# A change to a kernel

A Trainium2 kernel in Tile for eight cores. Each change is traced through the code before it is run; then its result is given, and at the end why.

## The inputs

From the reference program:

~~~python
kernel_name = 'mk_vit_tower_postln_d1_tok_img768_r4_ef3a3f'
~~~

The reference program's inputs, by name, type and shape, before any split over the cores:

~~~text
x: bfloat16 [32, 3, 64, 64]
L0_tok_W: bfloat16 [192, 768]
L0_tok_b: bfloat16 [192]
L0_attn_in_proj_w: bfloat16 [4, 768, 192]
L0_attn_conv_w: bfloat16 [4, 384, 4]
L0_attn_conv_b: bfloat16 [4, 384]
L0_attn_x_proj_w: bfloat16 [4, 44, 384]
L0_attn_dt_proj_w: bfloat16 [4, 384, 12]
L0_attn_dt_proj_b: bfloat16 [4, 384]
L0_attn_A_log: bfloat16 [4, 384, 16]
L0_attn_D_param: bfloat16 [4, 384]
L0_attn_out_proj_w: bfloat16 [4, 192, 384]
L0_attn_ln_g: bfloat16 [4, 192]
L0_attn_ln_b: bfloat16 [4, 192]
L0_ffn_Wr: bfloat16 [8, 192]
L0_ffn_Wi: bfloat16 [8, 768, 192]
L0_ffn_bi: bfloat16 [8, 768]
L0_ffn_Wo: bfloat16 [8, 192, 768]
L0_ffn_bo: bfloat16 [8, 192]
~~~

## The kernel

This version passes the check below.

~~~python
import struct
import concourse.bass as bass
import concourse.tile as tile
from concourse import mybir
BF = mybir.dt.bfloat16
F32 = mybir.dt.float32
ACT = mybir.ActivationFunctionType
ALU = mybir.AluOpType
PSUM = bass.MemoryType.PSUM
L = 4
DM = 192
DI = 384
NST = 16
R = 12
NTOK = 64
NH = 2
TT = NTOK // NH
NS = TT // 16
GROUPS = [list(range(8))]
def input_shard_spec():
    ax = ("core_a", "core_b", "hbm")
    return {
        "x": (ax, None, None, None),
        "L0_ffn_Wi": (ax, None, None),
        "L0_ffn_bi": (ax, None),
        "L0_ffn_Wo": (ax, None, None),
    }
def kernel(tc, ins, outs):
    nc = tc.nc
    V, S, G, T = nc.vector, nc.scalar, nc.gpsimd, nc.tensor
    act = S.activation
    ins = {k: v[tuple(slice(None) for _ in v.shape)] for k, v in ins.items()}
    outs = [o[tuple(slice(None) for _ in o.shape)] for o in outs]
    from contextlib import ExitStack
    with ExitStack() as ctx:
        const = ctx.enter_context(tc.tile_pool(name="const", bufs=1))
        xr = const.tile([16, 3, 1024], BF, name="xr")
        tokw = const.tile([96, 2, 768], BF, name="tokw")
        inw = const.tile([128, 6, DM], BF, name="inw")
        outw = const.tile([96, 2, DI], BF, name="outw")
        convw = const.tile([128, L, 3, 4], BF, name="convw")
        xpw = const.tile([44, L, DI], BF, name="xpw")
        dtw = const.tile([128, L, 3, R], BF, name="dtw")
        dtb = const.tile([128, L, 3], BF, name="dtb")
        cb = const.tile([128, L, 3], BF, name="cb")
        alog = const.tile([128, L, 3, NST], BF, name="alog")
        dpar = const.tile([128, L, 3], BF, name="dpar")
        lng = const.tile([96, L, 2], BF, name="lng")
        lnb = const.tile([96, L, 2], BF, name="lnb")
        rows = const.tile([1, DM], BF, name="rows")
        my_in = const.tile([128, 3, DM], BF, name="my_in")
        my_out = const.tile([96, 2, DI], BF, name="my_out")
        wi = const.tile([128, 6, DM], BF, name="wi")
        wo = const.tile([96, 2, 768], BF, name="wo")
        wr = const.tile([8, DM], BF, name="wr")
        bo = const.tile([8, DM], BF, name="bo")
        wiT = const.tile([128, 2, 768], BF, name="wiT")
        def ld(out, in_, q=nc.sync):
            q.dma_start(out=out, in_=in_)
        for b in range(4):
            ld(xr[b * 4:(b + 1) * 4], ins["x"][b].rearrange("c (h y) w -> h c (y w)", y=16))
        ld(tokw[:], ins["L0_tok_W"].rearrange("(c p) f -> p c f", p=96))
        ld(convw[:], ins["L0_attn_conv_w"].rearrange("l (p c) k -> p l c k", p=128))
        ld(dpar[:], ins["L0_attn_D_param"].rearrange("l (p c) -> p l c", p=128))
        ld(inw[:].rearrange("p (s c) h -> p s c h", s=2), ins["L0_attn_in_proj_w"][0].rearrange("(s p c) h -> p s c h", p=128, s=2))
        ld(dtw[:], ins["L0_attn_dt_proj_w"].rearrange("l (p c) r -> p l c r", p=128))
        xps = ins["L0_attn_x_proj_w"].rearrange("l e i -> e l i")
        ld(xpw[32:44], xps[0:12])
        ld(rows[:, 0:DM], ins["L0_tok_b"].unsqueeze(0))
        ld(cb[:], ins["L0_attn_conv_b"].rearrange("l (p c) -> p l c", p=128))
        ld(dtb[:], ins["L0_attn_dt_proj_b"].rearrange("l (p c) -> p l c", p=128))
        ld(xpw[0:32], xps[12:44])
        pid = nc.sync.partition_id()
        ld(my_in[:], ins["L0_attn_in_proj_w"].rearrange("l (s p c) h -> (l s) p c h", p=128, s=2)[bass.ds(pid, 1)].rearrange("o p c h -> (o p) c h"))
        ld(alog[:], ins["L0_attn_A_log"].rearrange("l (p c) n -> p l c n", p=128))
        for c in range(2):
            ld(lnb[:, :, c], ins["L0_attn_ln_b"].rearrange("l (c p) -> c p l", p=96)[c])
        ld(outw[:], ins["L0_attn_out_proj_w"][0].rearrange("(c p) i -> p c i", p=96))
        for c in range(2):
            ld(lng[:, :, c], ins["L0_attn_ln_g"].rearrange("l (c p) -> c p l", p=96)[c])
        ld(my_out[:], ins["L0_attn_out_proj_w"].rearrange("l (s p) i -> l p s i", p=96)[bass.ds(pid // 2, 1)].rearrange("o p s i -> (o p) s i"))
        ld(wi[:], ins["L0_ffn_Wi"][0].rearrange("(p f) h -> p f h", p=128))
        ld(wo[:], ins["L0_ffn_Wo"][0].rearrange("(c p) f -> p c f", p=96))
        ld(wr[:], ins["L0_ffn_Wr"])
        ld(bo[:], ins["L0_ffn_bo"])
        EN = mybir.EngineType
        ctx.enter_context(tc.manual_schedule(engines={EN.PE, EN.Activation, EN.DVE, EN.Pool}))
        S.preload_act_table_set("natural_log_exp_and_others")
        hsend = [const.tile([97, 2, TT], BF, name=f"hsend{h}") for h in range(NH)]
        hall = [const.tile([128, 8, 2, TT], BF, name=f"hall{h}") for h in range(NH)]
        identf = const.tile([128, 128], F32, name="identf")
        ident = const.tile([128, 128], BF, name="ident")
        G.memset(identf[:], 0.0)
        G.affine_select(out=identf[:], in_=identf[:], compare_op=ALU.not_equal, fill=1.0, base=0,
                        pattern=[[-1, 128]], channel_multiplier=1)
        V.tensor_copy(ident[:], identf[:])
        ones = const.tile([1, NTOK], BF, name="ones")
        V.memset(ones[:], 1.0)
        nmean = const.tile([96, DM], BF, name="nmean")
        V.memset(nmean[:], -1.0 / DM)
        ones97 = const.tile([97, 96], BF, name="ones97")
        V.memset(ones97[:], 1.0)
        onesf = const.tile([96, 96], F32, name="onesf")
        V.memset(onesf[:], 1.0)
        eps = const.tile([128, 1], F32, name="eps")
        V.memset(eps[:], 1e-5)
        e_hi = struct.unpack("f", struct.pack("I", struct.unpack("I", struct.pack("f", DM * 1e-5))[0] & 0xFFFF0000))[0]
        e_lo = DM * 1e-5 - e_hi
        xpad, dA, dblS, sqt = [], [], [], []
        for h in range(NH):
            xp_ = const.tile([128, 3, NS, 19], BF, name=f"xpad{h}")
            V.memset(xp_[:], 0.0)
            xpad.append(xp_)
            da_ = const.tile([128, 3, NST, NS, 16], F32, name=f"dA{h}")
            G.memset(da_[:, :, :, :, 0], 0.0)
            dA.append(da_)
            dblS.append(const.tile([32, TT], BF, name=f"dblS{h}"))
            sq_ = const.tile([97, 2, TT], BF, name=f"sqt{h}")
            V.memset(sq_[96:97, 0], e_hi)
            V.memset(sq_[96:97, 1], e_lo)
            sqt.append(sq_)
        for h in range(NH):
            G.memset(hsend[h][96:97], 1.0)
            G.memset(hall[h][96:128], 0.0)
        G.memset(wiT[96:128], 0.0)
        ld(wiT[96:97, 0, :].rearrange("o (f p) -> o f p", f=6), ins["L0_ffn_bi"].rearrange("o (p f) -> o f p", p=128))
        tokT = const.tile([128, 6, DM], BF, name="tokT")
        pT = const.tile([128, 6, NTOK], BF, name="pT")
        inwT = const.tile([96, 2, 768], BF, name="inwT")
        outC = const.tile([128, 3, DM], BF, name="outC")
        xpwT = const.tile([128, L, 3, 32], BF, name="xpwT")
        dtwT = const.tile([44, L, 3, 128], BF, name="dtwT")
        wcT = const.tile([128, L, 3, DI], BF, name="wcT")
        cdbT = const.tile([3, L, 2, 128], BF, name="cdbT")
        diag = const.tile([128, L, 3, 128, 5], BF, name="diag")
        identE = const.tile([128, 128, 5], BF, name="identE")
        cw5 = const.tile([128, L, 3, 5], BF, name="cw5")
        eA = const.tile([128, L, 3, NST], F32, name="eA")
        woT = const.tile([128, 6, DM], BF, name="woT")
        wrT = const.tile([96, 2, 8], F32, name="wrT")
        wshi = const.tile([96, 2 * DI], BF, name="wshi")
        walli = const.tile([96, 8, 2 * DI], BF, name="walli")
        wsho = const.tile([128, 3, DM], BF, name="wsho")
        wallo = const.tile([128, 8, 3, DM], BF, name="wallo")
        x0f = const.tile([96, 2, NTOK], F32, name="x0f")
        xT0 = const.tile([96, 2, NTOK], BF, name="xT0")
        hv = const.tile([96, 2, NTOK], F32, name="hv")
        hTf = const.tile([96, 2, NTOK], F32, name="hTf")
        work = ctx.enter_context(tc.tile_pool(name="work", bufs=2))
        big = ctx.enter_context(tc.tile_pool(name="big", bufs=1))
        with ExitStack() as mctx:
            psX = mctx.enter_context(tc.tile_pool(name="psX", bufs=1, space=PSUM))
            psB = mctx.enter_context(tc.tile_pool(name="psB", bufs=2, space=PSUM))
            pm_, py_, zo_ = [], [], []
            for h in range(NH):
                pm_.append(psX.tile([128, 512], F32, name=f"pm{h}"))
                py_.append(psX.tile([128, 512], F32, name=f"py{h}"))
                zo_.append(psX.tile([128, 512], F32, name=f"zo{h}"))
            tt = lambda e, o, a, b, op: e.tensor_tensor(out=o, in0=a, in1=b, op=op)
            sel = const.tile([32, NST], BF, name="sel")
            sel2 = const.tile([32, 2, 128], BF, name="sel2")
            selc = const.tile([32, 2], F32, name="selc")
            xr2 = const.tile([16, 3, 4, 256], BF, name="xr2")
            for c in range(3):
                V.tensor_copy(xr2[:, c].rearrange("p w (y x) -> p w y x", y=16), xr[:, c, :].rearrange("p (y w x) -> p w y x", y=16, w=4))
            V.tensor_copy(identE[:], ident[:].unsqueeze(2).to_broadcast([128, 128, 5]))
            pp = psB.tile([128, 6, NTOK], BF, name="B", tag="B")
            for c in range(3):
                for yh in range(2):
                    for wx in range(4):
                        T.transpose(pp[:, c * 2 + yh, wx * 16:(wx + 1) * 16], xr2[:, c, wx, yh * 128:(yh + 1) * 128], ident[0:16, 0:16])
            V.tensor_copy(pT[:].rearrange("p k (t w) -> p k t w", w=4), pp[:].rearrange("p k (w t) -> p k t w", w=4))
            for k in range(6):
                cc, yh = k // 2, k % 2
                if k % 3 == 0:
                    tw = (py_[1] if k else zo_[1])[:, 0:288].bitcast(BF).rearrange("p (k d) -> p k d", k=3)
                for e in range(2):
                    src = tokw[:, e, :].rearrange("p (y x c) -> p c y x", y=16, x=16)[:, cc, yh * 8:(yh + 1) * 8, :]
                    T.transpose(tw[:, k % 3, e * 96:(e + 1) * 96], src, ident[0:96, 0:96])
                if k == 2:
                    S.copy(tokT[:, 0:3, :], tw)
                if k == 5:
                    V.tensor_copy(tokT[:, 3:6, :], tw)
            blkI = const.tile([3, 3, TT], BF, name="blkI")
            V.tensor_copy(blkI[:], ident[0:3, 0:3].unsqueeze(2).to_broadcast([3, 3, TT]))
            def prep_sel():
                V.tensor_tensor(out=sel[:], in0=ident[0:32, 0:16], in1=ident[0:32, 16:32], op=ALU.add)
                V.reduce_sum(selc[:, 0:1], identf[0:32, 0:16], axis=mybir.AxisListType.X)
                V.reduce_sum(selc[:, 1:2], identf[0:32, 16:32], axis=mybir.AxisListType.X)
                V.tensor_copy(sel2[:], selc[:].unsqueeze(2).to_broadcast([32, 2, 128]))
            def embed():
                t = psB.tile([96, 2, NTOK], F32, name="B", tag="B")
                for c in range(2):
                    for k in range(6):
                        T.matmul(t[:, c, :], lhsT=tokT[:, k, c * 96:(c + 1) * 96], rhs=pT[:, k, :], start=k == 0, stop=False)
                    T.matmul(t[:, c, :], lhsT=rows[:, c * 96:(c + 1) * 96], rhs=ones[:], start=False, stop=True)
                S.copy(xT0[:], t[:])
                return t
            def prep_in0(s):
                bank = (py_[0], pm_[1])[s]
                t = bank[0:96, 0:384].bitcast(BF).rearrange("p (c e) -> p c e", c=2)
                for c in range(2):
                    for e in range(3):
                        T.transpose(t[:, c, e * 128:(e + 1) * 128], inw[:, s * 3 + e, c * 96:(c + 1) * 96], ident[:])
                return lambda: V.tensor_copy(inwT[:, :, s * DI:(s + 1) * DI], t)
            def prep_cw():
                G.tensor_copy(cw5[:, :, :, 0:4], convw[:])
                G.tensor_copy(cw5[:, :, :, 4], dpar[:])
            def prep_diag(l, c, e):
                tt(e, diag[:, l, c], identE[:], cw5[:, l, c, :].unsqueeze(1).to_broadcast([128, 128, 5]), ALU.mult)
            def prep_cdb(l0, l1):
                t = (py_[1] if l0 else zo_[0])[0:3, :].bitcast(BF).rearrange("p (l j d) -> p l j d", l=L, j=2)
                for l in range(l0, l1):
                    T.transpose(t[:, l, 0, :], cb[:, l, :], ident[:])
                    T.transpose(t[:, l, 1, :], dtb[:, l, :], ident[:])
                S.copy(cdbT[:, l0:l1], t[:, l0:l1])
            def prep_xp():
                t = psB.tile([128, L * 3, 32], BF, name="B", tag="B")
                for l in range(L):
                    for c in range(3):
                        T.transpose(t[:, l * 3 + c, :], xpw[0:32, l, :].rearrange("e (p c) -> e c p", c=3)[:, c, :], ident[0:32, 0:32])
                return lambda: V.tensor_copy(xpwT[:].rearrange("p l c e -> p (l c) e"), t[:])
            def prep_dt(l0, l1):
                t = psB.tile([64, 2, 3, 128], BF, name="B", tag="B")
                for l in range(l0, l1):
                    for c in range(3):
                        T.transpose(t[32:44, l - l0, c, :], dtw[:, l, c, :], ident[:])
                V.tensor_copy(dtwT[32:44, l0:l1], t[32:44, 0:l1 - l0])
            def prep_wc(l, c, e):
                t = psB.tile([128, DI], F32, name="B", tag="B") if l else (py_[0], py_[1], zo_[1])[c][:, 0:DI]
                T.matmul(t[:], lhsT=xpw[32:44, l, :].rearrange("e (p c) -> e c p", c=3)[:, c, :], rhs=dtwT[32:44, l].rearrange("r e d -> r (e d)"), start=True, stop=True)
                if l == 0:
                    return t
                S.copy(wcT[:, l, c, :], t[:])
            def prep_A():
                G.tensor_scalar(out=eA[:], in0=alog[:], scalar1=80.0, scalar2=None, op0=ALU.min)
            def prep_out(dst, src, banks):
                col = lambda o, c: src[:, o, :].rearrange("e (p c) -> e c p", c=3)[:, c, :]
                ta = banks[0][:, 0:2 * DM].rearrange("p (c d) -> p c d", c=2)
                tb = banks[1][:, 0:DM]
                for c in range(3):
                    t = ta[:, c, :] if c < 2 else tb
                    for o in range(2):
                        T.matmul(t, lhsT=col(o, c), rhs=nmean[:], start=o == 0 and c != 1, stop=False, skip_group_check=True)
                    for o in range(2):
                        T.matmul(t[:, o * 96:(o + 1) * 96], lhsT=col(o, c), rhs=ident[0:96, 0:96], start=False, stop=True, skip_group_check=True)
                def evac():
                    S.copy(dst[:, 0:2], ta)
                    S.copy(dst[:, 2], tb)
                return evac
            def prep_in_shard():
                t = py_[1][0:96, 0:DI].bitcast(BF).rearrange("p (c e) -> p c e", c=2)
                for c in range(2):
                    for e in range(3):
                        T.transpose(t[:, c, e * 128:(e + 1) * 128], my_in[:, e, c * 96:(c + 1) * 96], ident[:])
                return lambda: V.tensor_copy(wshi[:].rearrange("p (c e) -> p c e", c=2), t)
            cx = ExitStack()
            ccs = {}
            def send_in():
                ccs["cc"] = cc = cx.enter_context(tc.collective(replica_groups=GROUPS, shared_outs=[walli[:], wallo[:]], sems=2))
                ccs["inc"] = cc.remote_dma_broadcast_einops(walli[:], wshi[:], remote_sem=cc.sems[0], repeat="R p f -> S p R f")
            def send_out():
                cc = ccs["cc"]
                ccs["inco"] = cc.remote_dma_broadcast_einops(wallo[:], wsho[:], remote_sem=cc.sems[1], repeat="R p c f -> S p R c f")
            def wait_in():
                ccs["cc"].wait_inc(ccs["cc"].sems[0], ccs["inc"], acquire=[walli[:]])
            def wait_out():
                ccs["cc"].wait_inc(ccs["cc"].sems[1], ccs["inco"], acquire=[wallo[:]])
                cx.close()
            def w_in(l, s, c, e):
                if l == 0:
                    return inwT[:, c, s * DI + e * 128:s * DI + (e + 1) * 128]
                return walli[0:96, 2 * l + s, c * DI + e * 128:c * DI + (e + 1) * 128]
            def w_out(l, c):
                return outC[:, c, :] if l == 0 else wallo[:, 2 * l, c, :]
            st = {}
            def layer(l, h):
                pm, py, zo = pm_[h], py_[h], zo_[h]
                seq = lambda a: a.rearrange("p e (s t) -> p e s t", s=NS)
                blk = lambda b, i: b[:, i * 3 * TT:(i + 1) * 3 * TT].rearrange("p (e t) -> p e t", e=3)
                p_xi, p_cv, p_dt = blk(pm, 0), blk(pm, 1), blk(pm, 2)
                p_ss = pm[0:96, 9 * TT:10 * TT]
                p_z, p_y = blk(zo, 0), blk(py, 0)
                p_sy, p_sg = pm[0:96, 10 * TT:11 * TT], zo[0:96, 6 * TT:7 * TT]
                p_o = zo[0:96, 3 * TT:5 * TT].rearrange("p (c t) -> p c t", c=2)
                p_db = zo[0:32, 5 * TT:6 * TT]
                W = lambda shape, dt_, nm: (big if nm in ("E", "bc", "dtA", "dBu", "hs") else work).tile(shape, dt_, name=nm, tag=f"{nm}{h}")
                q = dict(st=st)
                sgx, sgz = W([128, 3, TT], F32, "sgx"), W([128, 3, TT], F32, "sgz")
                xc, zs, sz, yz, u = (W([128, 3, TT], BF, n) for n in ("xc", "zs", "sz", "yz", "u"))
                sa, sl, su, sm, sr, dt = (W([128, 3, TT], F32, n) for n in ("sa", "sl", "su", "sm", "sr", "dt"))
                E = W([32, NST, TT], BF, "E")
                bc = W([128, 2, NST, TT], BF, "bc")
                dtA = W([128, 3, NST, NS, 15], F32, "dtA")
                dBu, hs = W([128, 3, NST, TT], BF, "dBu"), W([128, 3, NST, TT], BF, "hs")
                X, Xb, Y = W([96, 2, TT], F32, "X"), W([96, 2, TT], BF, "Xb"), W([96, 2, TT], F32, "Y")
                pg, rs, ln, d = W([96, 2, TT], F32, "pg"), W([96, TT], F32, "rs"), W([96, TT], F32, "ln"), W([96, 2, TT], BF, "d")
                st[l, h] = (Xb, Y, d)
                if l:
                    pXb, pY, pd = st[l - 1, h]
                pb = {}
                E40 = 2.3538526683702e17
                gb = lambda a: a[:, l, :].unsqueeze(2).to_broadcast([96, 2, TT])
                def proj(s, dst, x, first, last):
                    for c in range(2):
                        for e in range(3):
                            T.matmul(dst[:, e, :], lhsT=w_in(l, s, c, e), rhs=x[:, c, :], start=first and c + e == 0, stop=last and c == 1, skip_group_check=True)
                def initx(e):
                    proj(0, p_xi, pXb if l else xT0[:, :, h * TT:(h + 1) * TT], True, l == 0)
                    for j in range(2):
                        T.matmul(pm[:, (1 + j) * 3 * TT:(2 + j) * 3 * TT], lhsT=cdbT[:, l, j, :], rhs=blkI[:].rearrange("k e t -> k (e t)"), start=False, stop=False, skip_group_check=True)
                def conv(e):
                    for c in range(3):
                        for k in range(4):
                            T.matmul(seq(p_cv)[:, c], lhsT=diag[:, l, c, :, k], rhs=xpad[h][:, c, :, k:k + 16], start=False, stop=k == 3, skip_group_check=True)
                def wdt(eng):
                    for e in range(3):
                        for c in range(3):
                            T.matmul(p_dt[:, e, :], lhsT=wcT[:, l, c, e * 128:(e + 1) * 128], rhs=xc[:, c, :], start=False, stop=c == 2, skip_group_check=True)
                def xproj(e):
                    for c in range(3):
                        T.matmul(p_db, lhsT=xpwT[:, l, c, :], rhs=xc[:, c, :], start=False, stop=c == 2, skip_group_check=True)
                def expand(j):
                    pb[j] = psB.tile([128, NST, TT], F32, name="B", tag="B")
                    T.matmul(pb[j][:], lhsT=sel2[:, j, :], rhs=E[:], start=True, stop=True)
                def mk_dtA(c, n0, n1, e):
                    tt(e, dtA[:, c, n0:n1], seq(dt[:])[:, c, :, 1:16].unsqueeze(1).to_broadcast([128, n1 - n0, NS, 15]),
                       eA[:, l, c, n0:n1].unsqueeze(2).unsqueeze(3).to_broadcast([128, n1 - n0, NS, 15]), ALU.mult)
                def mk_dA(c, n0, n1):
                    act(dA[h][:, c, n0:n1, :, 1:16], dtA[:, c, n0:n1], ACT.Exp, scale=-1.0)
                def scan(c, n0, n1):
                    V.tensor_tensor_scan(out=hs[:, c, n0:n1].rearrange("p n t -> p (n t)"),
                                         data0=dA[h][:, c, n0:n1].rearrange("p n s t -> p (n s t)"),
                                         data1=dBu[:, c, n0:n1].rearrange("p n t -> p (n t)"),
                                         initial=0.0, op0=ALU.mult, op1=ALU.add)
                def skip_D(e):
                    for c in range(3):
                        T.matmul(p_y[:, c, :], lhsT=diag[:, l, c, :, 4], rhs=xc[:, c, :], start=c == 0, stop=False, skip_group_check=True)
                def ysum(c, n0, n1):
                    for n in range(n0, n1):
                        T.matmul(p_y[:, c, :], lhsT=ident[:], rhs=dBu[:, c, n, :], start=False, stop=n == NST - 1, skip_group_check=True)
                def oproj(c0, c1):
                    for c in range(c0, c1):
                        for o in range(2):
                            T.matmul(p_o[:, o, :], lhsT=w_out(l, c)[:, o * 96:(o + 1) * 96], rhs=yz[:, c, :], start=False, stop=c == 2, skip_group_check=True)
                def ssum(e):
                    for c in range(2):
                        T.matmul(p_ss, lhsT=ones97[:], rhs=sqt[h][:, c, :], start=False, stop=c == 1, skip_group_check=True)
                def mk_X(e):
                    if l:
                        tt(e, X[:], pY[:], pd[:], ALU.add)
                    else:
                        tt(e, X[:], x0f[:, :, h * TT:(h + 1) * TT], gb(lnb), ALU.add)
                def mk_Y(e):
                    if l < L - 1:
                        tt(e, Y[:], X[:], lnb[:, l + 1, :].unsqueeze(2).to_broadcast([96, 2, TT]), ALU.add)
                    else:
                        tt(e, Y[:], X[:], x0f[:, :, h * TT:(h + 1) * TT], ALU.add)
                        for c in range(2):
                            T.matmul(p_sy, lhsT=onesf[:], rhs=Y[:, c, :], start=False, stop=c == 1, skip_group_check=True)
                def center(a, m):
                    V.scalar_tensor_tensor(out=a[:], in0=m.unsqueeze(1).to_broadcast([96, 2, TT]), scalar=-1.0 / DM, in1=a[:], op0=ALU.mult, op1=ALU.add)
                def mk_pg(e):
                    tt(V, pg[:], p_o, gb(lng), ALU.mult)
                    if l == L - 1:
                        for c in range(2):
                            T.matmul(p_sg, lhsT=onesf[:], rhs=pg[:, c, :], start=False, stop=c == 1, skip_group_check=True)
                def mk_d(e):
                    rb = rs[:].unsqueeze(1).to_broadcast([96, 2, TT])
                    if l < L - 1:
                        tt(V, d[:], pg[:], rb, ALU.mult)
                        return
                    hs_ = slice(h * TT, (h + 1) * TT)
                    center(pg, p_sg)
                    tt(V, pg[:], pg[:], rb, ALU.mult)
                    tt(V, hv[:, :, hs_], pg[:], Y[:], ALU.add)
                    hq = W([96, 2, TT], F32, "hq")
                    act(hq[:], hv[:, :, hs_], ACT.Square)
                    p_sq = py[0:96, 4 * TT:5 * TT]
                    for c in range(2):
                        T.matmul(p_sq, lhsT=onesf[:], rhs=hq[:, c, :], start=c == 0, stop=c == 1)
                    if h:
                        mm1(0, 4)
                        mm1(0, 5)
                    act(ln[:], p_sq, ACT.Ln, scale=1.0 / DM, bias=eps[0:96])
                    act(rs[:], ln[:], ACT.Exp, scale=-0.5)
                    tt(V, hsend[h][0:96], hv[:, :, hs_], rb, ALU.mult)
                    tt(V, hTf[:, :, hs_], hv[:, :, hs_], rb, ALU.mult)
                stt = V.scalar_tensor_tensor
                half = {"": (0, NST), "a": (0, NST // 2), "b": (NST // 2, NST)}
                f = {
                    "initx": initx,
                    "initz": lambda e: proj(1, p_z, pXb if l else xT0[:, :, h * TT:(h + 1) * TT], True, l == 0),
                    "projd": lambda e: proj(0, p_xi, pd, False, True) if l else None,
                    "xpad": lambda e: S.copy(xpad[h][:, :, :, 3:19], seq(p_xi)),
                    "conv": conv,
                    "relux": lambda e: act(sgx[:], p_cv, ACT.Relu, bias=1.0, scale=0.025),
                    "expx": lambda e: act(sgx[:], sgx[:], ACT.Exp, scale=-40.0),
                    "lnx": lambda e: act(sgx[:], sgx[:], ACT.Ln, bias=1.0, scale=E40),
                    "exp2x": lambda e: act(sgx[:], sgx[:], ACT.Exp, scale=-1.0),
                    "xc": lambda e: tt(V, xc[:], p_cv, sgx[:], ALU.mult),
                    "Xn": mk_X,
                    "Xb": lambda e: e.tensor_copy(Xb[:], X[:]) if l < L - 1 else None,
                    "Y": mk_Y,
                    "zd": lambda e: proj(1, p_z, pd, False, True) if l else None,
                    "reluz": lambda e: act(sgz[:], p_z, ACT.Relu, bias=1.0, scale=0.025),
                    "expz": lambda e: act(sgz[:], sgz[:], ACT.Exp, scale=-40.0),
                    "lnz": lambda e: act(sgz[:], sgz[:], ACT.Ln, bias=1.0, scale=E40),
                    "exp2z": lambda e: act(sgz[:], sgz[:], ACT.Exp, scale=-1.0),
                    "zs": lambda e: S.copy(zs[:], p_z),
                    "sz": lambda e: tt(e, sz[:], zs[:], sgz[:], ALU.mult),
                    "wdt": wdt,
                    "xproj": xproj,
                    "dblS": lambda e: S.copy(dblS[h][:], p_db),
                    "E": lambda e: tt(e, E[:], dblS[h][:].unsqueeze(1).to_broadcast([32, NST, TT]), sel[:].unsqueeze(2).to_broadcast([32, NST, TT]), ALU.mult),
                    "Abs": lambda e: act(sa[:], p_dt, ACT.Abs),
                    "expd": lambda e: act(sa[:], sa[:], ACT.Exp, scale=-1.0),
                    "su": lambda e: V.tensor_scalar(out=su[:], in0=sa[:], scalar1=1.0, scalar2=1.0, op0=ALU.add, op1=ALU.subtract),
                    "sm": lambda e: stt(out=sm[:], in0=p_dt, scalar=0.0, in1=sa[:], op0=ALU.max, op1=ALU.add),
                    "lnd": lambda e: act(sl[:], sa[:], ACT.Ln, bias=1.0),
                    "sr": lambda e: tt(e, sr[:], sm[:], su[:], ALU.subtract),
                    "dt": lambda e: tt(e, dt[:], sl[:], sr[:], ALU.add),
                    "exB": lambda e: expand(0),
                    "bcB": lambda e: S.copy(bc[:, 0], pb[0][:]),
                    "exC": lambda e: expand(1),
                    "bcC": lambda e: S.copy(bc[:, 1], pb[1][:]),
                    "u": lambda e: tt(e, u[:], dt[:], xc[:], ALU.mult),
                    "skipD": skip_D,
                    "yz01": lambda e: tt(V, yz[:, 0:2], p_y[:, 0:2], sz[:, 0:2], ALU.mult),
                    "yz2": lambda e: tt(V, yz[:, 2], p_y[:, 2], sz[:, 2], ALU.mult),
                    "o01": lambda e: oproj(0, 2),
                    "o2": lambda e: oproj(2, 3),
                    "sq": lambda e: act(sqt[h][0:96], p_o, ACT.Square),
                    "pg": mk_pg,
                    "ss": ssum,
                    "ln": lambda e: act(ln[:], p_ss, ACT.Ln, scale=1.0 / DM),
                    "rs": lambda e: act(rs[:], ln[:], ACT.Exp, scale=-0.5),
                    "d": mk_d,
                    "center": lambda: center(Y, p_sy),
                }
                for c in range(3):
                    for k, (n0, n1) in half.items():
                        f[f"dtA{c}{k}"] = lambda e, c=c, n0=n0, n1=n1: mk_dtA(c, n0, n1, e)
                        f[f"exp{c}{k}"] = lambda e, c=c, n0=n0, n1=n1: mk_dA(c, n0, n1)
                        f[f"scan{c}{k}"] = lambda e, c=c, n0=n0, n1=n1: scan(c, n0, n1)
                        f[f"hC{c}{k}"] = lambda e, c=c, n0=n0, n1=n1: tt(e, dBu[:, c, n0:n1], hs[:, c, n0:n1], bc[:, 1, n0:n1], ALU.mult)
                        f[f"y{c}{k}"] = lambda e, c=c, n0=n0, n1=n1: ysum(c, n0, n1)
                    f[f"dBu{c}"] = lambda e, c=c: tt(e, dBu[:, c], u[:, c].unsqueeze(1).to_broadcast([128, NST, TT]), bc[:, 0], ALU.mult)
                return f
            def prep_wi(c, g, e):
                t = psB.tile([96, DI], BF, name="B", tag="B")
                for f in range(3):
                    T.transpose(t[:, f * 128:(f + 1) * 128], wi[:, g * 3 + f, c * 96:(c + 1) * 96], ident[:])
                e(wiT[0:96, c, g * DI:(g + 1) * DI], t[:])
            def prep_wo(g, e):
                t = psB.tile([128, 2, DM], BF, name="B", tag="B")
                for f in range(2):
                    for o in range(2):
                        T.transpose(t[:, f, o * 96:(o + 1) * 96], wo[:, o, :].rearrange("e (p f) -> e f p", f=6)[:, g * 2 + f, :], ident[0:96, 0:96])
                e(woT[:, g * 2:g * 2 + 2, :], t[:])
            def prep_wr():
                t = psB.tile([96, 2, 8], BF, name="B", tag="B")
                for c in range(2):
                    T.transpose(t[:, c, :], wr[:, c * 96:(c + 1) * 96], ident[0:8, 0:8])
                S.copy(wrT[:], t[:])
            ORDER = [
                ("initx", -0.46, T), ("projd", 0.00, T), ("xpad", 0.36, S), ("conv", 0.65, T),
                ("relux", 1.46, S), ("expx", 1.74, S), ("initz", 0.98, T), ("lnx", 2.05, S),
                ("exp2x", 2.37, S), ("zd", 1.14, T), ("xc", 2.70, V), ("xproj", 2.98, T),
                ("dblS", 3.28, S), ("wdt", 3.08, T), ("reluz", 3.36, S), ("E", 3.66, G),
                ("Abs", 3.55, S), ("expz", 3.68, S), ("expd", 3.86, S), ("lnd", 4.17, S),
                ("sm", 4.17, V), ("su", 4.34, V), ("sr", 4.59, V), ("lnz", 4.35, S),
                ("dt", 4.88, V), ("Xn", 4.91, G), ("exB", 4.76, T), ("bcB", 5.39, S),
                ("dtA0a", 5.21, G), ("dtA2", 5.29, V), ("u", 5.86, V), ("dtA0b", 5.75, G),
                ("skipD", 5.57, T), ("exC", 6.25, T), ("exp2", 5.98, S), ("dtA1", 6.49, G),
                ("dBu1", 7.43, G), ("zs", 6.56, S), ("exp0a", 6.82, S), ("dBu2", 6.26, V),
                ("exp0b", 7.12, S), ("dBu0", 6.60, V), ("scan2b", 7.06, V), ("scan0", 7.65, V),
                ("exp1", 7.67, S), ("bcC", 8.17, S), ("hC2b", 8.81, G), ("scan1", 8.76, V),
                ("exp2z", 9.73, S), ("y2b", 9.51, T), ("hC0", 9.41, G), ("sz", 10.52, G),
                ("hC1", 10.05, V), ("y1", 10.54, T), ("scan2a", 10.38, V), ("y0", 11.08, T),
                ("Y", 11.84, G), ("hC2a", 11.09, V), ("y2a", 11.62, T), ("yz01", 12.23, V),
                ("yz2", 12.37, V), ("o01", 12.49, T), ("o2", 12.65, T), ("sq", 13.05, S),
                ("ss", 13.33, T), ("pg", 13.31, V), ("Xb", 13.47, G), ("ln", 13.66, S),
                ("rs", 13.89, S), ("d", 14.15, V),
            ]
            P = 7.18
            ff = [const.tile([128, 6, 8 * TT], BF, name=f"ff{h}") for h in range(NH)]
            part = [const.tile([96, 2, 8 * TT], BF, name=f"part{h}") for h in range(NH)]
            got = [const.tile([96, 8, 2, TT], BF, name=f"got{h}") for h in range(NH)]
            banks = [[(b, o) for b in (pm_[0], py_[0], zo_[0]) for o in (0, 256)],
                     [(py_[1], 0), (pm_[1], 0), (pm_[0], 0), (py_[0], 0), (pm_[0], 256), (py_[1], 256)]]
            def mm1(h, f):
                b, o = banks[h][f]
                for c in range(2):
                    T.matmul(b[:, o:o + 256].rearrange("p (r t) -> p r t", r=8), lhsT=wiT[:, c, f * 128:(f + 1) * 128], rhs=hall[h][:, :, c, :], start=c == 0, stop=c == 1)
            def gelu(h, f):
                b, o = banks[h][f]
                act(ff[h][:, f, :], b[:, o:o + 256], ACT.Gelu)
            def mm2(h, f):
                for o in range(2):
                    first = f == 0 and (o == 0 or h == 1)
                    T.matmul(pn[h][o], lhsT=woT[:, f, o * 96:(o + 1) * 96], rhs=ff[h][:, f, :], start=first, stop=f == 5, skip_group_check=True)
            fx = ExitStack()
            def send_h(h):
                if h == 0:
                    ccs["h"] = fx.enter_context(tc.collective(replica_groups=GROUPS, shared_outs=[a[0:97] for a in hall], sems=2))
                cc = ccs["h"]
                ccs["h", h] = cc.remote_dma_broadcast_einops(hall[h][0:97], hsend[h][:], remote_sem=cc.sems[h], repeat="R p c t -> S p R c t")
            def wait_h(h):
                ccs["h"].wait_inc(ccs["h"].sems[h], ccs["h", h], acquire=[hall[h][0:97]])
                if h:
                    fx.close()
            wps = []
            def warm(n):
                if not wps:
                    wps.append(psB.tile([128, 512], F32, name="B", tag="B"))
                for _ in range(n):
                    T.matmul(wps[0][:, 0:128], lhsT=ident[:], rhs=wcT[:, 0, 0, 0:128], start=True, stop=True)
            wc0, ev = [], {}
            prog = [
                (7 * P + 11.63, lambda: warm(3)),
                (7 * P + 11.85, lambda: warm(3)),
                (7 * P + 12.66, lambda: warm(7)),
                (7 * P + 11.9, lambda: send_h(0)),
                (7 * P + 11.91, lambda: wait_h(0)),
                (7 * P + 13.335, lambda: [mm1(0, f) for f in range(4)]),
                (-2.0, prep_cw),
                (-1.95, lambda: prep_diag(0, 0, V)),
                (-1.94, lambda: prep_diag(0, 1, V)),
                (-1.97, lambda: [prep_diag(1, c, G) for c in range(3)]),
                (-1.985, lambda: prep_in0(0)()),
                (-1.8, lambda: prep_diag(0, 2, V)),
                (-1.5, lambda: ev.update(x0=embed())),
                (-1.2, lambda: prep_cdb(0, 1)),
                (-1.1, lambda: prep_dt(0, 1)),
                (-1.0, lambda: V.tensor_copy(x0f[:], ev["x0"][:])),
                (-0.9, prep_sel),
                (-0.8, prep_A),
                (-0.7, lambda: prep_diag(2, 0, G)),
                (0.64, lambda: wc0.append(prep_wc(0, 0, None))),
                (0.66, lambda: wc0.extend(prep_wc(0, c, None) for c in (1, 2))),
                (0.67, lambda: ev.update(xp=prep_xp())),
                (0.68, lambda: V.tensor_copy(wcT[:, 0, 0, :], wc0[0])),
                (0.69, lambda: V.tensor_copy(wcT[:, 0, 1, :], wc0[1])),
                (0.7, lambda: ev["xp"]()),
                (0.71, lambda: ev.update(in1=prep_in0(1))),
                (2.38, lambda: S.copy(wcT[:, 0, 2, :], wc0[2])),
                (2.71, lambda: ev["in1"]()),
                (2.75, lambda: prep_diag(2, 1, V)),
                (2.76, lambda: prep_diag(2, 2, V)),
                (3.31, lambda: ev.update(sh=prep_in_shard())),
                (3.4, lambda: act(eA[:], eA[:], ACT.Exp)),
                (6.61, lambda: ev["sh"]()),
                (7.0, send_in),
                (7.7, lambda: prep_diag(3, 0, V)),
                (8.77, lambda: prep_diag(3, 1, V)),
                (9.8, lambda: prep_diag(3, 2, V)),
                (6.5, lambda: prep_dt(1, 3)),
                (7.0, lambda: prep_cdb(1, L)),
                (8.35, lambda: ev.update(o0=prep_out(outC, outw, (py_[1], psB.tile([128, 512], F32, name="B", tag="B"))))),
                (9.9, lambda: ev["o0"]()),
                (P + 8.3, lambda: ev.update(o1=prep_out(wsho, my_out, (psB.tile([128, 512], F32, name="B", tag="B"), psB.tile([128, 512], F32, name="B", tag="B"))))),
                (P + 9.9, lambda: ev["o1"]()),
                (P + 10.5, send_out),
                (2 * P - 1.0, wait_in),
                (2 * P + 8.0, wait_out),
                (2 * P + 2.75, lambda: prep_dt(3, 4)),
                (6 * P + 8.0, prep_wr),
            ]
            for i, (k, t) in enumerate([(1, 2.73), (1, 4.53), (1, 4.8), (2, 4.53), (3, 2.73), (3, 4.53), (4, 2.73), (4, 4.53), (5, 2.73)]):
                prog.append((k * P + t, lambda i=i: prep_wc(1 + i // 3, i % 3, S)))
            for i, (k, t) in enumerate([(5, 4.53), (6, 2.73), (6, 4.53), (7, 2.73)]):
                prog.append((k * P + t, lambda i=i: prep_wi(i // 2, i % 2, S.copy)))
            for i in range(3):
                prog.append((7 * P + 4.53 + 0.3 * i, lambda i=i: prep_wo(i, S.copy)))
            for l in range(L):
                for h in range(NH):
                    f = layer(l, h)
                    for n, t, e in ORDER:
                        if l == 0 and n == "initx":
                            t = -0.05
                        if l == 0 and n == "initz":
                            t = max(t, 3.2 if h == 0 else 0.0)
                        if l == 0 and h == 0 and n in ("zd", "reluz", "expz", "lnz"):
                            t += 0.7
                        if l == L - 1 and n == "pg":
                            prog.append(((2 * l + h) * P + t - 0.01, f["center"]))
                        prog.append(((2 * l + h) * P + t, lambda g=f[n], e=e: g(e)))
            prog.sort(key=lambda e: e[0])
            for _, f in prog:
                f()
            send_h(1)
            wait_h(1)
            S.preload_act_table_set("gelu_and_others")
            pnA = psB.tile([96, 2, 8 * TT], F32, name="B", tag="B")
            pnB = wps[0]
            pn = [[pnA[:, 0, :], pnA[:, 1, :]], [pnB[0:96, 0:256], zo_[0][0:96, 0:256]]]
            warm(4)
            warm(3)
            pl = zo_[1][0:NTOK, 0:8]
            for c in range(2):
                T.matmul(pl, lhsT=hTf[:, c, :], rhs=wrT[:, c, :], start=c == 0, stop=c == 1)
            lg = const.tile([NTOK, 8], F32, name="lg")
            mx = const.tile([NTOK, 8], F32, name="mx")
            sm2 = const.tile([NTOK, 1], F32, name="sm2")
            ex = const.tile([NTOK, 8], F32, name="ex")
            wgt = const.tile([NTOK, 8], BF, name="wgt")
            V.tensor_copy(lg[:], pl)
            V.max(mx[:], lg[:])
            V.tensor_scalar(out=sm2[:], in0=mx[:, 0:1], scalar1=mx[:, 1:2], scalar2=-0.5, op0=ALU.add, op1=ALU.mult)
            gelu(0, 0)
            gelu(0, 1)
            act(ex[:], lg[:], ACT.Tanh, bias=sm2[:])
            V.tensor_scalar(out=ex[:], in0=ex[:], scalar1=0.5, scalar2=0.5, op0=ALU.mult, op1=ALU.add)
            V.scalar_tensor_tensor(out=wgt[:], in0=lg[:], scalar=mx[:, 1:2], in1=ex[:], op0=ALU.is_ge, op1=ALU.mult)
            for f in range(2, 6):
                gelu(0, f)
            warm(6)
            mm2(0, 0)
            mm2(0, 1)
            mm1(1, 0)
            mm2(0, 2)
            mm1(1, 1)
            pw = zo_[1][0:8, 8:40].bitcast(BF)
            T.transpose(pw, wgt[:], ident[0:NTOK, 0:NTOK])
            wT = const.tile([8, NTOK], BF, name="wT")
            V.tensor_copy(wT[:], pw)
            mm2(0, 3)
            mm1(1, 2)
            mm1(1, 3)
            gelu(1, 0)
            gelu(1, 1)
            gelu(1, 2)
            pwb = zo_[1][0:96, :].rearrange("p (e t) -> p e t", e=8)
            for e in range(8):
                T.matmul(pwb[:, e, :], lhsT=ident[0:8, e:e + 1].to_broadcast([8, 96]), rhs=wT[:], start=True, stop=True)
            wb = const.tile([96, 8, NTOK], BF, name="wb")
            V.tensor_copy(wb[:], pwb)
            mm2(0, 4)
            mm1(1, 4)
            mm2(0, 5)
            mm1(1, 5)
            V.tensor_copy(part[0][:], pnA[:])
            for f in range(3, 6):
                gelu(1, f)
            for f in range(6):
                mm2(1, f)
            pf = pm_[1][0:NTOK, 256:256 + DM]
            T.matmul(pf, lhsT=wT[:], rhs=bo[:], start=True, stop=False, skip_group_check=True)
            for c in range(2):
                T.matmul(pf[:, c * 96:(c + 1) * 96], lhsT=hTf[:, c, :], rhs=identf[0:96, 0:96], start=False, stop=False, skip_group_check=True)
            V.tensor_copy(part[1][:, 0, :], pn[1][0])
            S.copy(part[1][:, 1, :], pn[1][1])
            S.preload_act_table_set("natural_log_exp_and_others")
            prod = [const.tile([96, 8, 2, TT], BF, name=f"prod{h}") for h in range(NH)]
            with tc.collective(replica_groups=GROUPS, shared_outs=[a[:] for a in got], sems=2) as cc:
                inc = [cc.remote_dma_broadcast_einops(got[h][:], part[h][:], remote_sem=cc.sems[h], rearrange="R p c (S t) -> S p R c t") for h in range(NH)]
                for h in range(NH):
                    cc.wait_inc(cc.sems[h], inc[h], acquire=[got[h][:]])
            for h in range(NH):
                for r in range(0, 8, 4):
                    V.tensor_tensor(out=prod[h][:, r:r + 4], in0=got[h][:, r:r + 4], in1=wb[:, r:r + 4, h * TT:(h + 1) * TT].unsqueeze(2).to_broadcast([96, 4, 2, TT]), op=ALU.mult)
                for r in range(8):
                    for c in range(2):
                        T.matmul(pf[h * TT:(h + 1) * TT, c * 96:(c + 1) * 96], lhsT=prod[h][:, r, c, :], rhs=ident[0:96, 0:96], start=False, stop=r == 7, skip_group_check=True)
            def layernorm(dst, src):
                st = work.tile([NTOK, 6], F32, name="st", tag="st")
                mv = work.tile([NTOK, 3], F32, name="mv", tag="mv")
                V.bn_stats(st[:], src)
                V.bn_aggr(mv[:, 0:2], st[:])
                act(mv[:, 2:3], mv[:, 1:2], ACT.Ln, bias=eps[0:NTOK])
                act(mv[:, 2:3], mv[:, 2:3], ACT.Exp, scale=-0.5)
                V.tensor_scalar(out=dst, in0=src, scalar1=mv[:, 0:1], scalar2=mv[:, 2:3], op0=ALU.subtract, op1=ALU.mult)
            res = const.tile([NTOK, DM], BF, name="res")
            layernorm(res[:], pf)
            every = const.tile([NTOK, 8, DM], BF, name="every")
            with tc.collective(replica_groups=GROUPS, shared_outs=[every[:]], sems=1) as cc:
                (recv,) = cc.sems
                inc = cc.remote_dma_broadcast_einops(every[:], res[:], remote_sem=recv, repeat="R p f -> S p R f")
                cc.wait_inc(recv, inc, acquire=[every[:]])
            nc.sync.dma_start(out=outs[0].rearrange("(r b) t f -> (b t) r f", r=8), in_=every[:])
~~~

## The check

Each version is built for the chip and then run in the instruction-level simulator with its race detector on. The run must end, and the outputs must be finite and agree with the reference within bounds. A version can fail by a data race, a semaphore race, a deadlock, NaN or inf, wrong values, a read of memory that it has not written, or a refusal by the build. The simulator fills memory that was never written with NaN and refuses most reads of bytes that still belong to an earlier tile. Tile gives a tile its slot at its first write; tiles of one tag take their slots in the order in which the code first writes them, while other ready work may be reordered; a deadlock over slots is found when the kernel is built.

## Change 1, to the kernel above

~~~diff
--- before.py
+++ after.py
@@ -209,11 +209,13 @@
             def prep_diag(l, c, e):
                 tt(e, diag[:, l, c], identE[:], cw5[:, l, c, :].unsqueeze(1).to_broadcast([128, 128, 5]), ALU.mult)
             def prep_cdb(l0, l1):
-                t = (py_[1] if l0 else zo_[0])[0:3, :].bitcast(BF).rearrange("p (l j d) -> p l j d", l=L, j=2)
+                t = (py_[0] if l0 else zo_[0])[0:3, :].bitcast(BF).rearrange("p (l j d) -> p l j d", l=L, j=2)
                 for l in range(l0, l1):
                     T.transpose(t[:, l, 0, :], cb[:, l, :], ident[:])
                     T.transpose(t[:, l, 1, :], dtb[:, l, :], ident[:])
-                S.copy(cdbT[:, l0:l1], t[:, l0:l1])
+                if l0 == 0:
+                    S.copy(cdbT[:, l0:l1], t[:, l0:l1])
+                return lambda: V.tensor_copy(cdbT[:, l0:l1], t[:, l0:l1])
             def prep_xp():
                 t = psB.tile([128, L * 3, 32], BF, name="B", tag="B")
                 for l in range(L):
@@ -225,7 +227,7 @@
                 for l in range(l0, l1):
                     for c in range(3):
                         T.transpose(t[32:44, l - l0, c, :], dtw[:, l, c, :], ident[:])
-                V.tensor_copy(dtwT[32:44, l0:l1], t[32:44, 0:l1 - l0])
+                return lambda: V.tensor_copy(dtwT[32:44, l0:l1], t[32:44, 0:l1 - l0])
             def prep_wc(l, c, e):
                 t = psB.tile([128, DI], F32, name="B", tag="B") if l else (py_[0], py_[1], zo_[1])[c][:, 0:DI]
                 T.matmul(t[:], lhsT=xpw[32:44, l, :].rearrange("e (p c) -> e c p", c=3)[:, c, :], rhs=dtwT[32:44, l].rearrange("r e d -> r (e d)"), start=True, stop=True)
@@ -314,8 +316,8 @@
                         for k in range(4):
                             T.matmul(seq(p_cv)[:, c], lhsT=diag[:, l, c, :, k], rhs=xpad[h][:, c, :, k:k + 16], start=False, stop=k == 3, skip_group_check=True)
                 def wdt(eng):
-                    for e in range(3):
-                        for c in range(3):
+                    for c in range(3):
+                        for e in range(3):
                             T.matmul(p_dt[:, e, :], lhsT=wcT[:, l, c, e * 128:(e + 1) * 128], rhs=xc[:, c, :], start=False, stop=c == 2, skip_group_check=True)
                 def xproj(e):
                     for c in range(3):
@@ -527,15 +529,16 @@
                 (-2.0, prep_cw),
                 (-1.95, lambda: prep_diag(0, 0, V)),
                 (-1.94, lambda: prep_diag(0, 1, V)),
-                (-1.97, lambda: [prep_diag(1, c, G) for c in range(3)]),
+                (-1.97, lambda: [prep_diag(1, c, G) for c in range(2)]),
                 (-1.985, lambda: prep_in0(0)()),
                 (-1.8, lambda: prep_diag(0, 2, V)),
                 (-1.5, lambda: ev.update(x0=embed())),
                 (-1.2, lambda: prep_cdb(0, 1)),
-                (-1.1, lambda: prep_dt(0, 1)),
+                (-1.1, lambda: prep_dt(0, 1)()),
                 (-1.0, lambda: V.tensor_copy(x0f[:], ev["x0"][:])),
                 (-0.9, prep_sel),
                 (-0.8, prep_A),
+                (-0.79, lambda: prep_diag(1, 2, G)),
                 (-0.7, lambda: prep_diag(2, 0, G)),
                 (0.64, lambda: wc0.append(prep_wc(0, 0, None))),
                 (0.66, lambda: wc0.extend(prep_wc(0, c, None) for c in (1, 2))),
@@ -546,28 +549,30 @@
                 (0.71, lambda: ev.update(in1=prep_in0(1))),
                 (2.38, lambda: S.copy(wcT[:, 0, 2, :], wc0[2])),
                 (2.71, lambda: ev["in1"]()),
-                (2.75, lambda: prep_diag(2, 1, V)),
-                (2.76, lambda: prep_diag(2, 2, V)),
+                (3.3, lambda: prep_diag(2, 1, V)),
+                (P + 8.0, lambda: prep_diag(2, 2, V)),
                 (3.31, lambda: ev.update(sh=prep_in_shard())),
-                (3.4, lambda: act(eA[:], eA[:], ACT.Exp)),
-                (6.61, lambda: ev["sh"]()),
-                (7.0, send_in),
+                (0.5, lambda: act(eA[:], eA[:], ACT.Exp)),
+                (7.66, lambda: ev["sh"]()),
+                (7.9, send_in),
                 (7.7, lambda: prep_diag(3, 0, V)),
-                (8.77, lambda: prep_diag(3, 1, V)),
+                (2 * P + 8.0, lambda: prep_diag(3, 1, V)),
                 (9.8, lambda: prep_diag(3, 2, V)),
-                (6.5, lambda: prep_dt(1, 3)),
-                (7.0, lambda: prep_cdb(1, L)),
+                (6.5, lambda: ev.update(d1=prep_dt(1, 3))),
+                (7.67, lambda: ev["d1"]()),
+                (0.705, lambda: ev.update(cdb=prep_cdb(1, L))),
+                (2.72, lambda: ev["cdb"]()),
                 (8.35, lambda: ev.update(o0=prep_out(outC, outw, (py_[1], psB.tile([128, 512], F32, name="B", tag="B"))))),
                 (9.9, lambda: ev["o0"]()),
-                (P + 8.3, lambda: ev.update(o1=prep_out(wsho, my_out, (psB.tile([128, 512], F32, name="B", tag="B"), psB.tile([128, 512], F32, name="B", tag="B"))))),
-                (P + 9.9, lambda: ev["o1"]()),
-                (P + 10.5, send_out),
+                (2 * P + 3.3, lambda: ev.update(o1=prep_out(wsho, my_out, (py_[0], psB.tile([128, 512], F32, name="B", tag="B"))))),
+                (2 * P + 4.53, lambda: ev["o1"]()),
+                (2 * P + 5.3, send_out),
                 (2 * P - 1.0, wait_in),
-                (2 * P + 8.0, wait_out),
-                (2 * P + 2.75, lambda: prep_dt(3, 4)),
+                (2 * P + 10.0, wait_out),
+                (2 * P + 2.75, lambda: prep_dt(3, 4)()),
                 (6 * P + 8.0, prep_wr),
             ]
-            for i, (k, t) in enumerate([(1, 2.73), (1, 4.53), (1, 4.8), (2, 4.53), (3, 2.73), (3, 4.53), (4, 2.73), (4, 4.53), (5, 2.73)]):
+            for i, (k, t) in enumerate([(1, 2.73), (1, 4.53), (2, 2.71), (2, 4.54), (3, 2.73), (3, 4.53), (4, 2.73), (4, 4.53), (5, 2.73)]):
                 prog.append((k * P + t, lambda i=i: prep_wc(1 + i // 3, i % 3, S)))
             for i, (k, t) in enumerate([(5, 4.53), (6, 2.73), (6, 4.53), (7, 2.73)]):
                 prog.append((k * P + t, lambda i=i: prep_wi(i // 2, i % 2, S.copy)))
@@ -580,7 +585,7 @@
                         if l == 0 and n == "initx":
                             t = -0.05
                         if l == 0 and n == "initz":
-                            t = max(t, 3.2 if h == 0 else 0.0)
+                            t = max(t, 3.29 if h == 0 else 0.0)
                         if l == 0 and h == 0 and n in ("zd", "reluz", "expz", "lnz"):
                             t += 0.7
                         if l == L - 1 and n == "pg":
~~~

### Trace

1. Hunks in the diff's order.
 - `prep_cdb`: bank for `l0>0` moves from `py_[1]` to `py_[0]`; its evacuation becomes a returned VectorE copy; `l0==0` keeps `S.copy`.
 - `prep_dt`: its `dtwT` copy is returned as a lambda; psB tag "B", `bufs=2`.
 - `wdt`: loops over c and e are swapped, in `p_dt` of `pm`.
 - First `prog` hunk: `prep_diag(1,2)` goes to -0.79; `prep_dt(0,1)()` is called.
 - Second `prog` hunk: `diag(2,1)`, `diag(2,2)` and `diag(3,1)` move; `eA` Exp goes 3.4 to 0.5; `sh` evacuation to 7.66; `send_in` to 7.9; `prep_dt(1,3)` is split 6.5/7.67; `prep_cdb(1,L)` is split 0.705/2.72; `prep_out` o1 takes `py_[0]` plus one psB tile at 2P+3.3, evacuated 2P+4.53; `send_out` 2P+5.3; `wait_out` 2P+10.0; `prep_dt(3,4)()`.
 - `prep_wc` list: (1,4.8) becomes (2,2.71), and (2,4.53) becomes (2,4.54).
 - `initz` of l=0, h=0 goes 3.2 to 3.29.

2. `prep_cdb(1, L)` in `py_[0]`. With P=7.18, the neighbours on that bank are `prep_in0(0)()` at -1.985 (evacuated in the same call), `prep_wc(0,0)` at 0.64 (columns 0:384, read by `V.tensor_copy(wcT[:, 0, 0, :], wc0[0])` at 0.68), then the transposes at 0.705, the copy at 2.72, and `skipD` at 5.57. Do the transposes destroy an unread `wc0[0]`? The read at 0.68 precedes 0.705 in program order, so the tracked dependency holds the transposes back. Slices l=1..3 are 512 bytes each, bytes 512 to 2047 of one bank, on 3 partitions. The copy takes exactly `t[:, 1:4]`, all written. First reader of `cdbT[:,1]` is layer 1 `initx` at 2P-0.46=13.90. Layer 0 reads `cdbT[:,0]`, filled by the retained `S.copy` at -1.2. Closed.

3. Written-bits of `py_[0]`. Can leftover bits corrupt `p_y`? `skip_D` issues `start=c == 0` over 128 partitions; the Trainium skill's PSUM page says such a matmul clears the bits of the whole bank on the quadrants it writes, so later c and n matmuls overwrite first and then add. Closed.

4. `py_[1]`: `prep_in_shard` writes at 3.31 and is now read at 7.66. Its next writer is `prep_out` o0 at 8.35; the old cdb user at 7.0 is gone. `skipD` for h=1 is at 12.75. `send_in` at 7.9 follows the `wshi` write at 7.66. Had `send_in` stayed at 7.0 it would read unwritten bytes, but both moved. `wait_in` at 13.36 follows the send, and `initx` at 13.90 is the first `walli` reader. Closed.

5. Deferred `prep_dt(1,3)`. Psum slots, two in all: `exB` 4.76 released by `bcB` 5.39; `exC` 6.25 held until `bcC` 8.17; `prep_dt` 6.5 takes the slot `bcB` freed and holds it until 7.67. Does anything ask for a third slot before 7.67? The next psB tile is o0's at 8.35, after both releases. O0 lasts until 9.9; `prep_wc(1,0)` at 9.91 has a slot. `prep_wc(1,1)` at 11.71 evacuates at once; `exB` of h=1 is at 11.94. No engine cycle: PE at 6.5 waits on ScalarE's 5.39 work, which needs only `exB` at 4.76. `dtwT[...,1]` is written at 7.67 and first read at 9.91. Every `prep_dt` lambda is called: `prep_dt(0,1)()`, `ev["d1"]()`, `prep_dt(3,4)()`. The copied range, `t[32:44, 0:2]`, is the written one.

6. Early psB slots: `pp`, then `embed` (-1.5, last read at -1.0 by the `x0f` copy), `prep_dt(0,1)` -1.1 evacuated at once, `prep_xp` 0.67 read at 0.7. `prep_dt(0,1)` reuses the slot of `pp`, already read into `pT`. On VectorE 0.68, 0.69 and 0.7 wait on PE work at 0.64 to 0.67, and PE at 0.705 waits on 0.68; the chain runs one way.

7. `prep_wc` times. i=2 gives `prep_wc(1,2)` at 2P+2.71=17.07. Layer 1 `wdt` for h=0 is at 2P+3.08=17.44. Is `wcT[:,1,2]` written in time? Yes, the `S.copy` is traced at 17.07. Middle: i=5, `prep_wc(2,2)` at 3P+4.53 against `wdt` at 4P+3.08. Last: i=8 at 5P+2.73 against 6P+3.08, with `dtwT[...,3]` from 2P+2.75=17.11. Closed.

8. `prep_out` o1 at 2P+3.3=17.66. Is `py_[0]` free? Layer 0, h=0 reads `p_y` last in `yz2` at 12.37; layer 1 starts `skipD` at 2P+5.57=19.93, after `ev["o1"]()` at 18.89. The start flags: c=0 starts and clears the bank, c=1 has no start and overwrites columns 192:384 whose bits are clear, c=2 starts in the other bank. Slots: `bcC` of h=1 was at 15.35; 17.07 and 17.11 evacuate themselves; o1 holds one tile until 18.89; `prep_wc(2,0)` at 18.90 and `exB` at 19.12 follow. The slot count never exceeds two.

9. `send_out` at 19.66 is after the `wsho` copies at 18.89. `wait_out` at 2P+10.0=24.36 is before `o01` of layer 1 at 2P+12.49=26.85, the first `wallo` reader; layer 0 uses `outC`. Semaphore `sems[1]` still has one send and one wait; `sems[0]` likewise. `ccs["inco"]` is set before its use. `cx.close()` stays with `wait_out`, after both waits; the h collective opens at 7P+11.9. The body of the collective helper is not printed, but its order of open, two sends, two waits, close is unchanged.

10. `wdt`: each `p_dt[:, e, :]` still gets c=0,1,2 after the bias from `initx`, with no start flag, so sums are those of before in the same c order per region.

11. `initz` at 3.29: it starts in `zo_[0]` and clears bits. `xproj` (2.98) has finished its three matmuls into `p_db`, and `dblS` at 3.28 reads it earlier in program order. Could the clear lose `p_db`? Only bits clear, and the read is earlier anyway. `reluz` is at 4.06, after 3.29. `inwT` s=1 is filled at 2.71.

12. `eA`: `prep_A` at -0.8 precedes the in-place Exp at 0.5; `dtA0a` at 5.21 reads later. Diagonals: `(1,2)` at -0.79 before 2P+0.65; `(2,2)` at 15.18 before 4P+0.65=29.37; `(3,1)` at 22.36 before 6P+0.65=43.73. `cw5` is complete from -2.0. `-1.97` covers c=0,1 and -0.79 covers c=2, so no slice is missing.

13. Operand legality: the new VectorE copies read one PSUM input in bf16 and write SBUF; the PSUM page allows reads of any dtype at element alignment. No GpSimd instruction gains a PSUM operand, and no SBUF tile is added.

14. No fault was found. The riskiest new access is o1 in `py_[0]`, a bank live for layer 0 and layer 1; `(2 * P + 4.53, lambda: ev["o1"]())` before `skipD` at 2P+5.57 closes it. Remaining doubt lies with unprinted collective internals under the later `send_out`. The forecast is that the version passes.

Verdict before the run: it passes the check (chance of passing: 91 in 100).

### Result

The version passed the check.

## Why change 1 passed

A near version deadlocked:

~~~text
concourse.bass_interp.DeadlockException: Deadlock detected!
Tile B_919 (needed by I-920, InstMatmult from kernel.py::233) is waiting for a slot of tag 'B' (without tag= or offset=, a tile's tag is its name) of pool 'psB' (bufs=2); all of that tag's slots are held by B_882, B_883.
If the tiles on a line above must be live at the same time, raise bufs= for their tag or give some of them another tag.
Core 0, ins I-921, InstTensorCopy from kernel.py::236 deadlocked waiting for instruction I-920, InstMatmult from kernel.py::233 to complete in instruction I-921
[cut]
~~~

From that version to this one:

~~~diff
--- before.py
+++ after.py
@@ -565,13 +565,13 @@
                 (8.35, lambda: ev.update(o0=prep_out(outC, outw, (py_[1], psB.tile([128, 512], F32, name="B", tag="B"))))),
                 (9.9, lambda: ev["o0"]()),
-                (P + 8.3, lambda: ev.update(o1=prep_out(wsho, my_out, (psB.tile([128, 512], F32, name="B", tag="B"), psB.tile([128, 512], F32, name="B", tag="B"))))),
-                (P + 9.9, lambda: ev["o1"]()),
-                (P + 10.5, send_out),
+                (2 * P + 3.3, lambda: ev.update(o1=prep_out(wsho, my_out, (py_[0], psB.tile([128, 512], F32, name="B", tag="B"))))),
+                (2 * P + 4.53, lambda: ev["o1"]()),
+                (2 * P + 5.3, send_out),
                 (2 * P - 1.0, wait_in),
-                (2 * P + 8.0, wait_out),
+                (2 * P + 10.0, wait_out),
                 (2 * P + 2.75, lambda: prep_dt(3, 4)()),
                 (6 * P + 8.0, prep_wr),
             ]
-            for i, (k, t) in enumerate([(1, 2.73), (1, 4.53), (2, 2.71), (2, 4.53), (3, 2.73), (3, 4.53), (4, 2.73), (4, 4.53), (5, 2.73)]):
+            for i, (k, t) in enumerate([(1, 2.73), (1, 4.53), (2, 2.71), (2, 4.54), (3, 2.73), (3, 4.53), (4, 2.73), (4, 4.53), (5, 2.73)]):
                 prog.append((k * P + t, lambda i=i: prep_wc(1 + i // 3, i % 3, S)))
             for i, (k, t) in enumerate([(5, 4.53), (6, 2.73), (6, 4.53), (7, 2.73)]):
~~~

The place most likely to break is tag "B" of psB, with `bufs=2`. In the near version o1 takes both slots at P+8.3 = 15.48, and `ev["o1"]()` returns them at P+9.9 = 17.08. `prep_wc(1, 2)`, moved to (2, 2.71) = 17.07, asks for a third tile just before that.

The message fits: tile B_919, needed by the matmul I-920, waits for a slot, with B_882 and B_883 holding both. These two are o1's pair: their numbers are consecutive, and the 35 numbers from 884 to 918 match the 35 instructions traced from o1's twelve matmuls up to `prep_wc(1, 2)`. Counted from the hunk headers, `kernel.py::233` is `prep_wc`'s matmul, and I-921 at 236 is its `S.copy`. The evacuation's copies are also on ScalarE and come later in program order, under `manual_schedule`. So I-921 waits for I-920, I-920 for a slot, and the slot for copies behind I-921.

The passing version breaks this with `(py_[0], psB.tile(...` at 2P+3.3 = 17.66: one psB tile, taken after `prep_wc(1, 2)` at 17.07 and `prep_dt(3, 4)` at 17.11 have evacuated, released at 18.89, before `prep_wc(2, 0)` at 18.90. `py_[0]` is idle from `yz2` at 12.37 to `skipD` at 19.93. In the original, `prep_wc` at (1, 4.8) = 11.98 and (2, 4.53) = 18.89 lay outside the 15.48 to 17.08 window. The rule comes from the check's text: tiles of one tag take their slots in the order in which the code first writes them; here `manual_schedule` also keeps ScalarE's copies in program order, and the message shows both slots held.

On a chip. No chip run of this version is shown, and a pass in the simulator leaves that open.

The trace in hindsight. The forecast was right. Step 8 decided it: one psB tile from 17.66 to 18.89, with 17.07 and 17.11 evacuated before it; those times recount correctly.

Step 9 is false in "open, two sends, two waits, close is unchanged". The order is `send_in` 7.9, `wait_in` 13.36, `send_out` 19.66, `wait_out` 24.36: send, wait, send, wait. The old order was also send, wait, send, wait (`send_out` at P+10.5 = 17.68), so the conclusion stands.

Step 9 left the helper's body open; the pass settles the later `send_out` for the checker.

To carry over. When a prep step is retimed between another step's PSUM allocation and its evacuation on the same engine, count the live tiles of the tag at each program time; here 17.07 against 17.08, with two slots, decided between a deadlock and a pass.
